# A change to a kernel

A Trainium2 kernel in Tile for eight cores. Each change is traced through the code before it is run; then its result is given, and at the end why.

## The inputs

From the reference program:

~~~python
kernel_name = 'mk_recurrent_d1_jaxref_r4_f56dfe'
_drawn_inputs = setup_float32
def setup_float32(seed: int=0):
    np.random.seed(seed)
    _w = jnp.asarray
    def _L0_attn_setup():
        import jax, jax.numpy as jnp
        import numpy as np
        HEADS = 16
        key = jax.random.key(0)
        ks = jax.random.split(key, 5)
        B, T, D = (2, 512, 512)
        s = 0.02
        return {'x': jax.random.normal(ks[0], (B, T, D), dtype=jnp.float32), 'Wq': jax.random.normal(ks[1], (D, D), dtype=jnp.float32) * s, 'Wk': jax.random.normal(ks[2], (D, D), dtype=jnp.float32) * s, 'Wv': jax.random.normal(ks[3], (D, D), dtype=jnp.float32) * s, 'Wo': jax.random.normal(ks[4], (D, D), dtype=jnp.float32) * s}
    _L0_attn_in = _L0_attn_setup()
    def _L0_ffn_setup():
        import jax, jax.numpy as jnp
        import numpy as np
        LN_EPS = 1e-05
        Q_EPS = 1e-05
        def ternary_quantize(w):
            scale = jnp.mean(jnp.abs(w))
            return jnp.clip(jnp.round(w / (scale + Q_EPS)), -1.0, 1.0)
        def layernorm(x, gamma, beta):
            mu = jnp.mean(x, axis=-1, keepdims=True)
            var = jnp.mean(jnp.square(x - mu), axis=-1, keepdims=True)
            return (x - mu) * jax.lax.rsqrt(var + LN_EPS) * gamma + beta
        key = jax.random.key(0)
        k_x, k_w = jax.random.split(key)
        B, S, D_IN, D_OUT = (4, 512, 512, 512)
        x = jax.random.normal(k_x, (B, S, D_IN), dtype=jnp.float32)
        std = np.sqrt(2.0 / D_OUT).astype(np.float32)
        weight = jax.random.normal(k_w, (D_OUT, D_IN), dtype=jnp.float32) * std
        bias = jnp.zeros((D_OUT,), dtype=jnp.float32)
        ln_gamma = jnp.ones((D_IN,), dtype=jnp.float32)
        ln_beta = jnp.zeros((D_IN,), dtype=jnp.float32)
        return {'x': x, 'weight': weight, 'bias': bias, 'ln_gamma': ln_gamma, 'ln_beta': ln_beta}
    _L0_ffn_in = _L0_ffn_setup()
    _d = {'L0_attn_x': _L0_attn_in['x'], 'L0_attn_Wq': _L0_attn_in['Wq'], 'L0_attn_Wk': _L0_attn_in['Wk'], 'L0_attn_Wv': _L0_attn_in['Wv'], 'L0_attn_Wo': _L0_attn_in['Wo'], 'L0_ffn_weight': _L0_ffn_in['weight'], 'L0_ffn_bias': _L0_ffn_in['bias'], 'L0_ffn_ln_gamma': _L0_ffn_in['ln_gamma'], 'L0_ffn_ln_beta': _L0_ffn_in['ln_beta']}
    _x0 = _d['L0_attn_x']
    _d['L0_attn_x'] = jax.random.normal(jax.random.fold_in(jax.random.key(0), 1), (2, 2048, 512), dtype=_x0.dtype)
    del _x0
    return _d
def setup_float32(seed=0):
    import zlib
    import numpy as np
    out = dict(_drawn_inputs(seed))
    spreads = {'L0_ffn_bias': (0.0, 0.8), 'L0_ffn_ln_gamma': (1.0, 0.6), 'L0_ffn_ln_beta': (0.0, 0.8)}
    factors = {'L0_attn_Wq': 8.0, 'L0_attn_Wk': 8.0}
    for name, (base, spread) in spreads.items():
        noise = np.random.default_rng([zlib.crc32(name.encode()), seed]).standard_normal(out[name].shape)
        drawn = base * np.exp(spread * noise) if base else spread * noise
        out[name] = jnp.asarray(drawn.astype(out[name].dtype))
    for name, factor in factors.items():
        out[name] = (out[name] * factor).astype(out[name].dtype)
    return out
def setup_inputs():
    return {k: jnp.asarray(v).astype(jnp.bfloat16) for k, v in setup_float32(0).items()}
~~~

## The kernel

This version passes the check below.

~~~python
from concourse import bass, mybir
from concourse.replica_groups import get_cc_xor_peer_info
ACT = mybir.ActivationFunctionType
OP = mybir.AluOpType
BF = mybir.dt.bfloat16
F32 = mybir.dt.float32
ENG = mybir.EngineType
N_CORES = 8
GROUPS = [list(range(N_CORES))]
T = 2048
D = 512
P = 128
NT = T // P
DH = 32
VW = 4 * DH
SCALE = 1.0 / (T ** 0.5)
EPS = 1e-5
CHUNKS = [(0, 256), (256, 512), (768, 512), (1280, 512), (1792, 256)]
OWN_TILES = [[0, 4], [1], [2], [3]]
W = 256
NS = T // W
def input_shard_spec():
    eight = ("core_a", "core_b", "hbm")
    return {
        "L0_attn_x": ("core_a", None, None),
        "L0_attn_Wq": (None, eight),
        "L0_attn_Wk": (None, eight),
        "L0_attn_Wv": (None, eight),
    }
def kernel(tc, ins, outs):
    nc = tc.nc
    x, out = ins["L0_attn_x"], outs[0]
    pid = nc.sync.partition_id()
    grp = nc.sync.snap(pid % 4)
    with (
        tc.sbuf_pool(name="const", bufs=1) as cst,
        tc.sbuf_pool(name="data", bufs=1) as dat,
        tc.sbuf_pool(name="work", bufs=2) as wrk,
        tc.sbuf_pool(name="probs", bufs=12) as prb,
        tc.sbuf_pool(name="hold", bufs=7) as hld,
        tc.psum_pool(name="ps_s", bufs=3) as ps_s,
        tc.psum_pool(name="ps_a", bufs=1) as ps_a,
        tc.psum_pool(name="ps_m", bufs=1) as ps_m,
    ):
        def bank(shape, dt, name):
            return ps_m.tile(shape, dt, name=name, tag="bank")
        def evac(on_act, dst, src):
            if on_act:
                nc.scalar.copy(dst, src)
            else:
                nc.vector.tensor_copy(dst, src)
        def own_of(i):
            k = next(k for k, m in enumerate(OWN_TILES) if i in m)
            r0 = sum(CHUNKS[m][1] // 4 for m in OWN_TILES[k] if m < i)
            return k, r0, CHUNKS[i][1] // 4
        xown = [dat.tile([P, D], BF, name=f"xown{k}") for k in range(4)]
        ends = x[:, :, :].rearrange("o (q r) d -> (o q) r d", r=256)[0:8:7, bass.ds(grp * 64, 64), :]
        nc.sync.dma_start(out=xown[0][:], in_=ends)
        for i in (1, 2, 3):
            t0, w = CHUNKS[i]
            src = x[0:1, t0:t0 + w, :][:, bass.ds(grp * P, P), :].rearrange("o p d -> (o p) d")
            nc.sync.dma_start(out=xown[i][:], in_=src)
        wsb = {}
        for name in ("Wk", "Wq", "Wv"):
            w = cst.tile([P, 4, 64], BF, name=f"w_{name}")
            nc.scalar.dma_start(out=w[:], in_=ins[f"L0_attn_{name}"][:, :].rearrange("(k p) c -> p k c", p=P))
            wsb[name] = w
        fw = cst.tile([P, 4, D], BF, name="fw")
        nc.sync.dma_start(out=fw[:], in_=ins["L0_ffn_weight"][:, :].rearrange("(k p) c -> p k c", p=P))
        wo = cst.tile([P, 4, D], BF, name="wo")
        gb = cst.tile([8, P], BF, name="gb")
        brow = cst.tile([1, D], BF, name="brow")
        def late_loads():
            nc.sync.dma_start(out=gb[0:4, :], in_=ins["L0_ffn_ln_gamma"][:].rearrange("(k p) -> k p", p=P))
            nc.sync.dma_start(out=gb[4:8, :], in_=ins["L0_ffn_ln_beta"][:].rearrange("(k p) -> k p", p=P))
            nc.sync.dma_start(out=brow[:], in_=ins["L0_ffn_bias"][:].rearrange("(o d) -> o d", o=1))
            nc.sync.dma_start(out=wo[:], in_=ins["L0_attn_Wo"][:, :].rearrange("(k p) c -> p k c", p=P))
        half = cst.tile([P, 4], F32, name="half")
        nc.gpsimd.memset(half[:], -0.5)
        idn = cst.tile([P, P], BF, name="idn")
        nc.gpsimd.memset(idn[:], 1.0)
        nc.gpsimd.affine_select(out=idn[:], in_=idn[:], pattern=[[-1, P]], base=0, channel_multiplier=1,
                                compare_op=OP.is_equal, fill=0.0)
        ones = cst.tile([1, P], BF, name="ones")
        nc.vector.memset(ones[:], 1.0)
        warm = cst.tile([1, 1], F32, name="warm")
        nc.scalar.activation(warm[:], half[0:1, 0:1], ACT.Exp)
        V = cst.tile([P, NT, VW], BF, name="V")
        fil = cst.tile([P, D], BF, name="fil")
        nc.vector.memset(fil[:], 0.0)
        ones_f = cst.tile([P, P], F32, name="ones_f")
        after = cst.tile([P, NT], BF, name="after")
        one = cst.tile([P, DH], BF, name="one")
        zero = cst.tile([P, D], BF, name="zero")
        vsum = cst.tile([P, NT], F32, name="vsum")
        def late_constants():
            nc.gpsimd.memset(ones_f[:], 1.0)
            nc.gpsimd.memset(one[:], 1.0)
            nc.gpsimd.memset(vsum[:], 0.0)
            nc.gpsimd.iota(after[:], pattern=[[-1, NT]], base=NT - 1, channel_multiplier=0,
                           allow_small_or_imprecise_dtypes=True)
        def spin(n):
            ps = bank([P, D], F32, "spin")
            for _ in range(n):
                nc.tensor.matmul(ps[:], lhsT=fil[:, 0:P], rhs=fil[:], start=True, stop=True)
        stt = [cst.tile([P, 6], F32, name=f"st{k}") for k in range(4)]
        mv = [cst.tile([P, 2], F32, name=f"mv{k}") for k in range(4)]
        rs = [cst.tile([P, 1], F32, name=f"rs{k}") for k in range(4)]
        xn = [dat.tile([P, D], BF, name=f"xn{k}") for k in range(4)]
        xoT = [dat.tile([P, 4, P], BF, name=f"xoT{k}") for k in range(4)]
        def stats(k):
            nc.vector.bn_stats(stt[k][:], xown[k][:])
            nc.vector.bn_aggr(mv[k][:], stt[k][:])
            nc.vector.tensor_scalar_add(rs[k][:], mv[k][:, 1:2], EPS)
            nc.gpsimd.tensor_tensor(rs[k][:], rs[k][:], half[:, 0:1], op=OP.pow)
        def norm(k):
            nc.vector.tensor_scalar(xn[k][:], xown[k][:], mv[k][:, 0:1], rs[k][:, 0:1], OP.subtract, OP.mult)
        def tr_own(k):
            tp = bank([P, 4, P], BF, "tp")
            for d in range(4):
                nc.tensor.transpose(tp[:, d, :], xn[k][:, d * P:(d + 1) * P], idn[:])
            yield 0.3
            evac(k < 2, xoT[k][:], tp[:])
        def send(dst, src, **pattern):
            cc, sems = link
            sem = sems.pop(0)
            inc = cc.remote_dma_broadcast_einops(dst, src, remote_sem=sem, **pattern)
            cc.wait_inc(sem, inc, acquire=[dst])
        def gather(got, rows):
            cc, sems = link
            sem = sems.pop(0)
            for arm in tc.SwitchCoreId([ENG.Pool], n=128):
                rank = arm.logical % N_CORES
                to = [get_cc_xor_peer_info(arm.logical ^ rank ^ r, r, node_id_4=arm.node_id_4) for r in range(N_CORES)]
                if rank:
                    cc.remote_dma(got[rows, rank, :], got[rows, 0, :], remote_sem=sem, pid=to[rank].peer_pid,
                                  routing_id=to[rank].peer_routing_id, dma_engine_mask=to[rank].peer_dma_mask)
                else:
                    total = sum(bin(to[r].peer_dma_mask).count("1") for r in range(1, N_CORES))
                    cc.wait_inc(sem, total, acquire=[got[rows, :, :]])
        xg = [dat.tile([P, N_CORES, 4, w // 4], BF, name=f"xg{i}") for i, (t0, w) in enumerate(CHUNKS)]
        def share(i):
            k, r0, n = own_of(i)
            send(xg[i][:], xoT[k][:, :, r0:r0 + n], repeat="R p k f -> S p R k f")
        qT, kT = {}, {}
        def place(c):
            i = next(i for i, (t0, w) in enumerate(CHUNKS) if t0 <= c * W < t0 + w)
            n = CHUNKS[i][1] // 4
            return i, (c * W - CHUNKS[i][0]) // n, W // n
        def proj_kq(c, name, ps=None, on_act=False):
            i, g0, ng = place(c)
            if ps is None:
                ps = bank([P, W], F32, "proj")[:]
            pz = ps.rearrange("p (g f) -> p g f", g=ng)
            for k in range(4):
                for b in range(2):
                    nc.tensor.matmul(pz[64 * b:64 * b + 64, :, :], lhsT=wsb[name][:, k, :],
                                     rhs=xg[i][:, 4 * b + g0:4 * b + g0 + ng, k, :], start=k == 0, stop=k == 3,
                                     tile_position=(0, 64 * b), skip_group_check=True)
                yield W * 0.00055
            to = kT if name == "Wk" else qT
            to[c] = dat.tile([P, W], BF, name=f"{name}{c}")
            evac(on_act, to[c][:], ps)
        def proj_v(j):
            i, g0, ng = place(j // 2)
            per = ng // 2
            n = P // per
            ps = bank([P, 2, 64], F32, "vps")
            for b in range(2):
                for k in range(4):
                    for u in range(per):
                        g = g0 + (j % 2) * per + u
                        nc.tensor.matmul(ps[u * n:(u + 1) * n, b, :], lhsT=xg[i][:, 4 * b + g, k, :],
                                         rhs=wsb["Wv"][:, k, :], start=k == 0, stop=k == 3,
                                         tile_position=(0, u * n), skip_group_check=True)
                yield 0.16
            nc.vector.tensor_scalar_mul(V[:, j, :], ps[:].rearrange("p b e -> p (b e)"), 0.5)
        mine = [dat.tile([64, 2, w], BF, name=f"mine{i}") for i, (t0, w) in enumerate(CHUNKS)]
        acc, probs, held = {}, {}, {}
        def make_bins(c):
            full = [(j, 0, W) for j in range(2 * c)]
            bins = [[(2 * c, 0, W), (2 * c + 1, P, W - P)]]
            return bins + [full[k:k + 2] for k in range(0, len(full), 2)]
        BINS = [make_bins(c) for c in range(NS)]
        def scores(c, q):
            t0 = c * W
            b = BINS[c][q]
            sc = [ps_s.tile([P, 2, 512], F32, name="sc") for h in range(2)]
            at = 0
            for (j, off, n) in b:
                for g in range(4):
                    r = slice(32 * g, 32 * g + 32)
                    nc.tensor.matmul(sc[g % 2][:, g // 2, at:at + n], lhsT=kT[j // 2][r, j % 2 * P:(j % 2 + 1) * P],
                                     rhs=qT[c][r, off:off + n], start=True, stop=True,
                                     tile_position=(32 * g, 0))
                at += n
            for h in range(2):
                pt = prb.tile([P, 2, 512], BF, name="pt")
                nc.scalar.activation(pt[:, :, 0:at], sc[h][:, :, 0:at], ACT.Exp, scale=SCALE)
                at2 = 0
                for (j, off, n) in b:
                    if j * P >= t0:
                        d = pt[:, :, at2:at2 + P]
                        nc.gpsimd.affine_select(out=d, in_=d, pattern=[[0, 2], [1, P]], base=0,
                                                channel_multiplier=-1, compare_op=OP.is_ge, fill=1.0)
                    at2 += n
                probs[c, q, h] = pt
        def values(c, q):
            b = BINS[c][q]
            last = q == len(BINS[c]) - 1
            if q == 0:
                acc[c] = ps_a.tile([P, 2, W], F32, name="acc")
            ps = acc[c]
            if q == 0:
                for g in range(4):
                    nc.tensor.matmul(ps[32 * g:32 * g + 32, 1, :], lhsT=one[:],
                                     rhs=after[:, 2 * c:2 * c + 2].unsqueeze(2).broadcast_to([P, 2, P]),
                                     start=True, stop=False, tile_position=(0, 32 * g), skip_group_check=True)
            pts = [probs.pop((c, q, h)) for h in range(2)]
            at = 0
            for z, (j, off, n) in enumerate(b):
                for part in range(2):
                    for g in range(4):
                        nc.tensor.matmul(ps[32 * g:32 * g + 32, part, off:off + n],
                                         lhsT=one[:] if part else V[:, j, g * DH:(g + 1) * DH],
                                         rhs=pts[g % 2][:, g // 2, at:at + n], start=False,
                                         stop=last and z == len(b) - 1,
                                         tile_position=(0, 32 * g), skip_group_check=True)
                at += n
            if last:
                if c == NS - 1:
                    finished("sums", *(f"s{e}" for e in range(NS - 1)))
                    for a in range(2):
                        invert(c, acc[c], a)
                        normalise(c, acc[c], a)
                    swap(c)
                else:
                    held[c] = hld.tile([P, 2, W], F32, name="held")
                    nc.vector.tensor_copy(held[c][:], acc.pop(c)[:])
        recvs = [dat.tile([P, N_CORES, w // 4], BF, name=f"recv{i}") for i, (t0, w) in enumerate(CHUNKS)]
        gots = [dat.tile([P, N_CORES, D], BF, name=f"got{k}") for k in range(4)]
        rec = {}
        def invert(c, src, a):
            if a == 0:
                rec[c] = wrk.tile([P, W], F32, name="rec")
            t = slice(a * P, (a + 1) * P)
            nc.vector.reciprocal(rec[c][:, t], src[:, 1, t])
        def normalise(c, src, a):
            i = place(c)[0]
            at = c * W - CHUNKS[i][0] + a * P
            j = 2 * c + a
            for b in range(2):
                r = slice(64 * b, 64 * b + 64)
                nc.vector.scalar_tensor_tensor(mine[i][:, b, at:at + P], src[r, 0, a * P:(a + 1) * P], vsum[r, j:j + 1],
                                         rec[c][r, a * P:(a + 1) * P], op0=OP.add, op1=OP.mult)
        def swap(c):
            i = place(c)[0]
            t0, w = CHUNKS[i]
            if (c + 1) * W == t0 + w:
                send(recvs[i][0:64, :, :], mine[i][:].rearrange("p b (g f) -> p (b g) f", f=w // 4), rearrange="R p S f -> S p R f")
        def release(c):
            finished("sums")
            h = held.pop(c)
            for a in range(2):
                invert(c, h, a)
                yield
            i = place(c)[0]
            at = c * W - CHUNKS[i][0]
            o = h[:, 0, :].rearrange("p (a t) -> p a t", t=P)
            nc.gpsimd.tensor_tensor(o, o, vsum[:, 2 * c:2 * c + 2].unsqueeze(2).broadcast_to([P, 2, P]), OP.add)
            for b in range(2):
                r = slice(64 * b, 64 * b + 64)
                nc.gpsimd.tensor_tensor(mine[i][:, b, at:at + W], h[r, 0, :], rec[c][r, :], OP.mult)
            swap(c)
        def tile_sums():
            ps = bank([P, NT], F32, "vs")
            for m in range(NT - 1, 0, -1):
                for g in range(4):
                    nc.tensor.matmul(ps[32 * g:32 * g + 32, 0:m], lhsT=V[:, m, g * DH:(g + 1) * DH], rhs=one[:, 0:m],
                                     start=m == NT - 1, stop=m == 1, tile_position=(0, 32 * g), skip_group_check=True)
            yield 1.0
            nc.vector.tensor_copy(vsum[:, 0:NT - 1], ps[:, 0:NT - 1])
        wqT = cst.tile([P, 4, D], BF, name="wqT")
        wgT = cst.tile([P, 4, D], BF, name="wgT")
        gbT = cst.tile([P, 8], F32, name="gbT")
        betaB = cst.tile([P, 4, P], BF, name="betaB")
        bias2 = cst.tile([P, D], F32, name="bias2")
        wqn = cst.tile([P, 4, D], BF, name="wqn")
        tot = cst.tile([P, 1], F32, name="tot")
        cc2 = cst.tile([P, 4], F32, name="cc2")
        fwf = fw[:].rearrange("p k c -> p (k c)")
        def weight_sum():
            nc.scalar.activation(wqn[:].rearrange("p k c -> p (k c)"), fwf, ACT.Abs, accum_out=tot[:])
        thr = cst.tile([P, 2], F32, name="thr")
        def threshold():
            ps = bank([P, 1], F32, "totp")
            nc.tensor.matmul(ps[:], lhsT=ones_f[:], rhs=tot[:], start=True, stop=True)
            c = 0.5 / (D * D)
            nc.vector.tensor_scalar(thr[:, 0:1], ps[:], c, 0.5 * EPS, OP.mult, OP.add)
            nc.vector.tensor_scalar(thr[:, 1:2], ps[:], -c, -0.5 * EPS, OP.mult, OP.add)
            yield
        def quantize(k):
            finished("thr")
            lo = wrk.tile([P, D], BF, name="lo")
            nc.vector.tensor_scalar(lo[:], fw[:, k, :], thr[:, 1:2], None, OP.is_lt)
            nc.vector.scalar_tensor_tensor(wqn[:, k, :], fw[:, k, :], thr[:, 0:1], lo[:], op0=OP.is_gt, op1=OP.subtract)
            yield
        def gate_terms():
            tg = bank([P, 8], BF, "tg")
            nc.tensor.transpose(tg[:], gb[:], idn[0:8, 0:8])
            yield
            nc.vector.tensor_copy(gbT[:], tg[:])
        def gate_scales():
            finished("gt")
            nc.vector.tensor_copy(betaB[:], gbT[:, 4:8].unsqueeze(2).broadcast_to([P, 4, P]))
            den = cst.tile([P, 4], F32, name="den2")
            for k in range(4):
                nc.vector.tensor_scalar(den[:, k:k + 1], mv[k][:, 1:2], 1.0 + EPS, EPS * EPS, OP.mult, OP.add)
            nc.vector.reciprocal(den[:], den[:])
            for k in range(4):
                nc.vector.scalar_tensor_tensor(cc2[:, k:k + 1], mv[k][:, 1:2], EPS, den[:, k:k + 1],
                                               op0=OP.add, op1=OP.mult)
            root = cst.tile([P, 4], F32, name="root")
            nc.gpsimd.memset(root[:], 0.5)
            nc.gpsimd.tensor_tensor(cc2[:], cc2[:], root[:], op=OP.pow)
            yield
        def quant_tr(k):
            finished(f"qz{k}", "gt")
            tp = bank([P, D], BF, "tp")
            for a in range(4):
                nc.tensor.transpose(tp[:, a * P:(a + 1) * P], wqn[:, a, k * P:(k + 1) * P], idn[:])
            yield 0.3
            nc.vector.tensor_copy(wqT[:, k, :], tp[:])
            nc.vector.tensor_scalar(wgT[:, k, :], wqT[:, k, :], gbT[:, k:k + 1], None, OP.mult)
        def gate_bias(z):
            finished("gs", *(f"qt{k}" for k in range(4)))
            cols = slice(z * 256, (z + 1) * 256)
            ps = bank([P, 256], F32, "bps")
            nc.tensor.matmul(ps[:], lhsT=ones[:], rhs=brow[:, cols], start=True, stop=False)
            for k in range(4):
                nc.tensor.matmul(ps[:], lhsT=betaB[:, k, :], rhs=wqT[:, k, cols], start=False, stop=k == 3)
            yield 0.5
            nc.vector.tensor_copy(bias2[:, cols], ps[:])
        gate = [cst.tile([P, D], F32, name=f"gate{k}") for k in range(4)]
        hs = {}
        def make_gate(a, z):
            finished(f"gb{z}")
            cols = slice(z * 256, (z + 1) * 256)
            ps = bank([P, 256], F32, "hps")
            for k in range(4):
                nc.tensor.matmul(ps[:], lhsT=xoT[a][:, k, :], rhs=wgT[:, k, cols], start=k == 0, stop=k == 3)
            yield 0.5
            if z == 0:
                hs[a] = wrk.tile([P, D], F32, name="h")
            nc.vector.scalar_tensor_tensor(hs[a][:, cols], ps[:], cc2[:, a:a + 1], bias2[:, cols], op0=OP.mult, op1=OP.add)
            if z:
                th = wrk.tile([P, D], F32, name="th")
                nc.scalar.activation(th[:], hs[a][:], ACT.Tanh, scale=0.5)
                def last():
                    nc.vector.scalar_tensor_tensor(gate[a][:], th[:], 1.0, hs[a][:], op0=OP.add, op1=OP.mult)
                    yield
                side(state["now"] + 2, f"gate{a}", last)
        def deliver(i, z):
            t0, w = CHUNKS[i]
            own, r0, n = own_of(i)
            rows = slice(r0, r0 + n)
            cols = slice(z * 256, (z + 1) * 256)
            recv, got = recvs[i], gots[own]
            finished(f"g{own}1", f"gate{own}", *(f"s{c}" for c in range((t0 + w) // W) if c < NS - 1))
            if z == 0:
                nc.vector.tensor_copy(recv[64:P, 0::2, :], recv[0:64, 1::2, :])
            ps = bank([P, 256], F32, "ops")
            for k in range(4):
                nc.tensor.matmul(ps[rows, :], lhsT=recv[:, 2 * k, :], rhs=wo[:, k, cols], start=k == 0, stop=k == 3,
                                 tile_position=(0, r0), skip_group_check=True)
            yield 0.5
            sg = wrk.tile([P, 256], F32, name="sg")
            nc.vector.tensor_tensor(sg[rows, :], ps[rows, :], gate[own][rows, cols], OP.mult)
            nc.vector.tensor_tensor(got[rows, 0, cols], sg[rows, :], xown[own][rows, cols], OP.add)
            if z == 0:
                return
            gather(got, rows)
            for b in range(2):
                dst = out[b, t0:t0 + w, :].rearrange("(g i) d -> i g d", g=4)
                nc.sync.dma_start(out=dst, in_=got[rows, 4 * b:4 * b + 4, :])
        order = [(c, q) for c in range(NS) for q in range(len(BINS[c]))]
        tasks, sides, done, state = [], [], set(), {"now": 0, "cur": None}
        def task(at, name, f, *a):
            tasks.append((name, at, f, a))
        def side(at, name, f, *a):
            sides.append((name, at, f, a))
        def piece():
            t = next((t for t in tasks if t[1] <= state["now"]), None)
            if t:
                tasks.remove(t)
                for _ in t[2](*t[3]):
                    pass
                done.add(t[0])
        def side_piece():
            if state["cur"] is None:
                t = next((t for t in sides if t[1] <= state["now"]), None)
                if t is None:
                    return
                sides.remove(t)
                state["cur"] = t[0], t[2](*t[3])
            name, gen = state["cur"]
            try:
                next(gen)
            except StopIteration:
                done.add(name)
                state["cur"] = None
        def finished(*names):
            for n in names:
                if n in done:
                    continue
                t = next((t for t in tasks if t[0] == n), None)
                if t:
                    tasks.remove(t)
                    for _ in t[2](*t[3]):
                        pass
                    done.add(n)
                    continue
                if state["cur"]:
                    for _ in state["cur"][1]:
                        pass
                    done.add(state["cur"][0])
                    state["cur"] = None
                    if n in done:
                        continue
                t = next(t for t in sides if t[0] == n)
                sides.remove(t)
                for _ in t[2](*t[3]):
                    pass
                done.add(n)
        def run(*gens):
            for g in gens:
                for _ in g:
                    pass
        for j in range(4):
            task(0, f"v{j}", proj_v, j)
        for n in ("Wk", "Wq"):
            task(1, f"{n}2", proj_kq, 2, n)
        for j in (4, 5):
            task(1, f"v{j}", proj_v, j)
        for c in (3, 4):
            for n in ("Wk", "Wq"):
                task(3, f"{n}{c}", proj_kq, c, n)
        for j in (6, 7, 8, 9):
            task(4, f"v{j}", proj_v, j)
        task(5, "thr", threshold)
        for k in range(4):
            side(6, f"qz{k}", quantize, k)
        for c in (5, 6):
            for n in ("Wk", "Wq"):
                task(6, f"{n}{c}", proj_kq, c, n)
        for j in range(10, 16):
            task(7, f"v{j}", proj_v, j)
        task(8, "sums", tile_sums)
        task(8, "gt", gate_terms)
        side(11, "gs", gate_scales)
        for c, z in enumerate((9, 9, 9, 12, 17, 23, 30)):
            side(z, f"s{c}", release, c)
        for k in range(4):
            task(11, f"qt{k}", quant_tr, k)
        for z in range(2):
            task(12, f"gb{z}", gate_bias, z)
        for n in ("Wk", "Wq"):
            task(13, f"{n}7", proj_kq, 7, n)
        for i in range(4):
            for z in range(2):
                task((13, 14, 17, 19)[i], f"g{i}{z}", make_gate, i, z)
            for z in range(2):
                task((16, 18, 23, 34)[i], f"d{i}{z}", deliver, i, z)
        queue = []
        def attend():
            c, q = queue.pop(0)
            for j in {j for j, _, _ in BINS[c][q]}:
                finished(f"v{j}")
            values(c, q)
        link = [None, None]
        shared = [t[:] for t in (*xg, *recvs, *gots)]
        with (
            tc.manual_schedule(engines={ENG.PE, ENG.DVE, ENG.Activation, ENG.Pool}),
            tc.collective(replica_groups=GROUPS, shared_outs=shared, sems=15) as cc,
        ):
            link[:] = cc, list(cc.sems)
            late_constants()
            spin(14)
            stats(0)
            stats(1)
            norm(0)
            run(tr_own(0))
            share(0)
            norm(1)
            run(tr_own(1))
            share(1)
            spin(7)
            stats(2)
            stats(3)
            norm(2)
            norm(3)
            run(proj_kq(0, "Wk", ps_s.tile([P, 2, 512], F32, name="sc")[:, 0, 0:W], True),
                proj_kq(0, "Wq", ps_a.tile([P, 2, W], F32, name="acc")[:, 0, :]), tr_own(2))
            share(2)
            late_loads()
            for z, (c, q) in enumerate(order):
                state["now"] = z
                if z == 3:
                    nc.vector.memset(zero[:], 0.0)
                    for g in gots:
                        nc.sync.dma_start(out=g[:, 1:N_CORES, :], in_=zero[:].unsqueeze(1).broadcast_to([P, N_CORES - 1, D]))
                if z == 9:
                    for g in gots:
                        nc.vector.memset(g[:, 1, 0:1], 0.0)
                if q == 0 and c > 1:
                    finished(f"Wk{c}")
                    finished(f"Wq{c}")
                scores(c, q)
                queue.append((c, q))
                if z == 0:
                    weight_sum()
                    run(proj_kq(1, "Wk", ps_s.tile([P, 2, 512], F32, name="sc")[:, 0, 0:W]),
                        proj_kq(1, "Wq", ps_a.tile([P, 2, W], F32, name="acc")[:, 0, :]), tr_own(3))
                    share(3)
                    share(4)
                    continue
                piece()
                side_piece()
                if len(queue) > 2:
                    attend()
                piece()
            while queue:
                piece()
                side_piece()
                attend()
            finished(*(t[0] for t in tasks + sides))
            run(deliver(4, 0), deliver(4, 1))
~~~

## The check

Each version is built for the chip and then run in the instruction-level simulator with its race detector on. The run must end, and the outputs must be finite and agree with the reference within bounds. A version can fail by a data race, a semaphore race, a deadlock, NaN or inf, wrong values, a read of memory that it has not written, or a refusal by the build. The simulator fills memory that was never written with NaN and refuses most reads of bytes that still belong to an earlier tile. Tile gives a tile its slot at its first write; tiles of one tag take their slots in the order in which the code first writes them, while other ready work may be reordered; a deadlock over slots is found when the kernel is built.

## Change 1, to the kernel above

~~~diff
--- before.py
+++ after.py
@@ -239,7 +239,7 @@
                     nc.vector.tensor_copy(held[c][:], acc.pop(c)[:])
         recvs = [dat.tile([P, N_CORES, w // 4], BF, name=f"recv{i}") for i, (t0, w) in enumerate(CHUNKS)]
         gots = [dat.tile([P, N_CORES, D], BF, name=f"got{k}") for k in range(4)]
-        rec = {}
+        rec, sent = {}, {}
         def invert(c, src, a):
             if a == 0:
                 rec[c] = wrk.tile([P, W], F32, name="rec")
@@ -257,6 +257,7 @@
             i = place(c)[0]
             t0, w = CHUNKS[i]
             if (c + 1) * W == t0 + w:
+                sent[i] = state["now"]
                 send(recvs[i][0:64, :, :], mine[i][:].rearrange("p b (g f) -> p (b g) f", f=w // 4), rearrange="R p S f -> S p R f")
         def release(c):
             finished("sums")
@@ -351,10 +352,10 @@
                 nc.tensor.matmul(ps[:], lhsT=xoT[a][:, k, :], rhs=wgT[:, k, cols], start=k == 0, stop=k == 3)
             yield 0.5
             if z == 0:
-                hs[a] = wrk.tile([P, D], F32, name="h")
+                hs[a] = dat.tile([P, D], F32, name=f"h{a}")
             nc.vector.scalar_tensor_tensor(hs[a][:, cols], ps[:], cc2[:, a:a + 1], bias2[:, cols], op0=OP.mult, op1=OP.add)
             if z:
-                th = wrk.tile([P, D], F32, name="th")
+                th = dat.tile([P, D], F32, name=f"th{a}")
                 nc.scalar.activation(th[:], hs[a][:], ACT.Tanh, scale=0.5)
                 def last():
                     nc.vector.scalar_tensor_tensor(gate[a][:], th[:], 1.0, hs[a][:], op0=OP.add, op1=OP.mult)
@@ -386,11 +387,11 @@
         order = [(c, q) for c in range(NS) for q in range(len(BINS[c]))]
         tasks, sides, done, state = [], [], set(), {"now": 0, "cur": None}
         def task(at, name, f, *a):
-            tasks.append((name, at, f, a))
+            tasks.append((name, at if callable(at) else lambda: at, f, a))
         def side(at, name, f, *a):
             sides.append((name, at, f, a))
         def piece():
-            t = next((t for t in tasks if t[1] <= state["now"]), None)
+            t = next((t for t in tasks if t[1]() <= state["now"]), None)
             if t:
                 tasks.remove(t)
                 for _ in t[2](*t[3]):
@@ -466,11 +467,14 @@
             task(12, f"gb{z}", gate_bias, z)
         for n in ("Wk", "Wq"):
             task(13, f"{n}7", proj_kq, 7, n)
+        def arrived(i):
+            return lambda: sent[i] + 5 if i in sent and f"gate{own_of(i)[0]}" in done else len(order)
+        for i in range(4):
+            for z in range(2):
+                task(arrived(i), f"d{i}{z}", deliver, i, z)
         for i in range(4):
             for z in range(2):
                 task((13, 14, 17, 19)[i], f"g{i}{z}", make_gate, i, z)
-            for z in range(2):
-                task((16, 18, 23, 34)[i], f"d{i}{z}", deliver, i, z)
         queue = []
         def attend():
             c, q = queue.pop(0)
~~~

### Trace

1. Hunks in order.
 - H1: adds the Python dict `sent`.
 - H2: `swap` records `sent[i] = state["now"]`.
 - H3: `h` and `th`, [128,512] F32, leave `wrk` (2 slots per tag) for `dat` under names `h{a}`, `th{a}`.
 - H4: `task` stores a callable time, and `piece` calls it.
 - H5: the `d{i}{z}` tasks for i 0..3 get time `arrived(i)` and stand before the `g` tasks in the list.
 - Banks, operands and semaphore code are not edited.

2. Callable times. `lambda: at` closes over the parameter of one `task` call, so each task keeps its own number. `finished` unpacks neither `t[1]` nor calls it; `side_piece` still compares the plain numbers of `side`. `arrived` tests `i in sent` before it reads `sent[i]`, so no KeyError arises there.

3. New list order. Could `deliver` force `g{own}1` before `g{own}0`, so that `hs[a]` is missing? That needs a run of the schedule. `BINS[c]` has c+1 bins, so `order` has 36 steps, with c starting at z = 0,1,3,6,10,15,21,28. From z=1 each step runs two pieces.
 - z1..z3: v0,v1; v2,v3; forced Wk2,Wq2, then v4,v5.
 - z4,z5: Wk3,Wq3; Wk4,Wq4.
 - z6: v6,v7, with `thr` forced by `quantize(0)`. z7: v8,v9.
 - z8,z9: Wk5,Wq5; Wk6,Wq6. z10..z12: v10 to v15.
 - z13: sums, gt. z14,z15: qt0..qt3. z16: gb0,gb1. z17: Wk7,Wq7.
 - z18: g00,g01. z19: g10,g11. z20: g20,g21. z21: g30,g31.
 Every g pair is thus done by z21, provided that no d is eligible earlier. Eligibility needs `gate` in `done`, which itself needs g{own}1. The order 0 then 1 is kept.

4. Side list. `release` takes three `next` calls, the others two.
 - qz0..qz3: z6..z13. gs: z14, closed at z15.
 - s0: z16,17,18, so `sent[0]=18`. s1: z19..21. s2: z22..24, `sent[1]=24`.
 - s3: z25..27. s4: z28..30, `sent[2]=30`. s5: z31..33. s6: z34, z35 and the first trip of `while queue`, `sent[3]=35`.
 The `gate{a}` sides are appended behind s6, and at each choice an eligible s stands ahead of them. `gate0` starts only in the second trip of `while queue`. It is not yet in `done` when the last `piece()` is called. Hence no d runs in the loop; all eight run in the final `finished(...)`. The intent of early delivery is missed, but that is speed.

5. The final `finished`. `tasks + sides` is a new list, so removals do not disturb the iteration. d00 is removed and run; its own `finished` finds g01 done, then `gate0` in neither `done` nor `tasks`. `state["cur"]` holds gate0, suspended at its yield and not executing, so it is drained and added. gate1..gate3 are found in `sides`. All s names are done by `values(7, last)`. No `next` without a match and no re-entered generator occurs. A side's own `finished` asks only for thr, gt or sums, whose bodies call no `finished`.

6. Does every send have its data before it is made? s0 at z16 follows `values(0,0)` at z2; s4 at z28 follows its last bin (index 14), attended at z16; s6 at z34 follows index 27, attended at z29. `held[c]` exists each time, and seven `hld` slots cover c=0..6. `rec` takes two slots in order c=0..7; each is read within its own release (that of c=7 within `values`) before the one after next is written.

7. h and th over the long gap. The four gates now complete at the tail while all four h/th pairs have been written by z21. With two slots per tag, h2 would wait for a read of h0 that DVE issues much later behind it. The diff gives each its own tile, so `hs[a]` and `th` of all four stay live together, and `last` reads the pair closed over in its own call. `hs[a]` gets columns 0:256 at z=0 and 256:512 at z=1, before the Tanh and before `last`. No unwritten bytes are read.

8. Space in bytes per partition, padded to 32.
 - cst: 1536+4096+4096+256+1024 = 11008; half, idn, ones, warm 576; V 4096; fil, ones_f, after, one, zero, vsum 2720; st/mv/rs 384; wqT, wgT, gbT, betaB, bias2, wqn 15392; tot, cc2, thr, den2, root 160; gate 8192. Sum 42528.
 - dat: xown, xn, xoT 12288; xg 32768; k/q 8192; mine 8192; recv 8192; gots 32768; h, th 16384. Sum 118784.
 - wrk: rec, lo, sg at 1024 each, twice: 6144. prb 24576. hld 14336.
 Total 206368. The Trainium skill's SBUF page gives about 208 KiB usable, which leaves about 6,500. It fits.

9. PSUM. Only tag "bank" serves the moved work. Each `deliver` runs to its end before another task, so "ops" tiles are taken and read (DVE `sg`) one after another. DVE's read of `ps[rows,:]` is on a bank that PE has finished through Tile's dependency. `ps_a` holds acc[7], read before `swap(7)`, and nobody claims it afterwards. No ring of slots appears.

10. Cross-core order. Could a peer's gather land in `got` before the zero DMA or the memset? The memset `g[:, 1, 0:1]` at z=9 overlaps the zero DMA's bytes and is ahead of s0's `reciprocal` in the DVE queue, which the Trainium skill calls strict FIFO. The Pool multiply depends on that reciprocal, and the send on it. A peer's `deliver(i)` reads `recvs[i]`, acquired only after all eight sends. So my zeroing precedes every peer gather, now with more distance.

11. Deadlock over engines. PE first waits on recv 0 after swap(7) on every core; all five swap sends are issued ahead of any deliver, so none of them stands behind a wait on `recv`. Semaphores: 5 shares, 5 swaps, 5 gathers = 15 = `sems=15`, popped in the same order on every core because the schedule does not depend on rank. Each operation has its own semaphore, so back-to-back gathers cannot fill each other's counts.

12. `got` rows. d0 writes got0 rows 0:64 and deliver(4) rows 64:128; gather and output DMA of d0 touch rows 0:64 only. The local copy to `recv[64:P, 0::2]` stays off the remotely written rows 0:64 and occurs once, at z=0 of each chunk.

13. Weighing. The riskiest access is the late read of `th`/`hs` in `last`, closed by `th = dat.tile([P, D], F32, name=f"th{a}")` and its `h{a}` twin; next is space, closed by the sum. How the builder handles five gathers at the tail is not shown, but their dependencies are complete. Forecast: the version should pass, with all deliveries at the tail.

Verdict before the run: it passes the check (chance of passing: 87 in 100).

### Result

The version passed the check.

## Why change 1 passed

A near version deadlocked:

~~~text
concourse.bass_interp.DeadlockException: Deadlock detected!
Tile h_1552 (needed by I-1553, InstTensorScalarPtr from kernel.py::356) is waiting for a slot of tag 'h' (without tag= or offset=, a tile's tag is its name) of pool 'work' (bufs=2); all of that tag's slots are held by h_1455, h_1505.
Tile hps_1571 (needed by I-1572, InstMatmult from kernel.py::352) is waiting for a slot of tag 'bank' of pool 'ps_m' (bufs=1); all of that tag's slots are held by hps_1547.
If the tiles on a line above must be live at the same time, raise bufs= for their tag or give some of them another tag.
[cut]
~~~

From that version to this one:

~~~diff
--- before.py
+++ after.py
@@ -353,8 +353,8 @@
             yield 0.5
             if z == 0:
-                hs[a] = wrk.tile([P, D], F32, name="h")
+                hs[a] = dat.tile([P, D], F32, name=f"h{a}")
             nc.vector.scalar_tensor_tensor(hs[a][:, cols], ps[:], cc2[:, a:a + 1], bias2[:, cols], op0=OP.mult, op1=OP.add)
             if z:
-                th = wrk.tile([P, D], F32, name="th")
+                th = dat.tile([P, D], F32, name=f"th{a}")
                 nc.scalar.activation(th[:], hs[a][:], ACT.Tanh, scale=0.5)
                 def last():
~~~

The place most easily broken is the long life of `hs[a]` and `th`. The engines under `tc.manual_schedule` include DVE, so its instructions keep the order in which the code writes them. The g tasks write `h` for a = 0, 1, 2, 3 at z = 18 to 21. The side `gate{a}`, which reads `h` and `th` last, stands behind s0 to s6. Only gate0 starts before the final `finished(...)`, in the second trip of `while queue`.

With `wrk.tile(..., name="h")` and two slots, the third `h` needs the first one's slot. The read that frees it, in `last`, stands behind that very write on DVE. The message shows this: `h_1552` waits while `h_1455` and `h_1505` hold both slots of tag 'h'. The line on `hps_1571` follows from it: `hps_1547` keeps the only 'bank' slot because the DVE instruction due to read it is I-1553, the blocked one.

`dat.tile([P, D], F32, name=f"h{a}")` and its `th{a}` twin give all four gates their own tiles, so no write waits for a slot. `th` had the same two-slot limit; its deadlock alone was not run. In the first kernel each `deliver` pair followed its `make_gate` pair, and its `finished(..., f"gate{own}", ...)` freed the slots in time. The rule comes from the code and the message.

On a chip. No chip run of this version is shown, and a pass in the simulator leaves that open.

The trace in hindsight. The forecast was right. Step 7 decided it, on the schedule worked out in steps 3 and 4: all four h/th pairs are written by z21, and the gates complete only at the tail. The near version's message confirms the wait of the third `h` on the first. The sum in step 8 recounts to 206368 bytes, and the accepted build settles that space suffices. The pass also settles, for the simulator, step 13's doubt about the gathers at the tail, which rested on unseen handling by the builder.

To carry over. When a change postpones the last reader of a tile past later writes of the same tag on an engine kept in program order, count how many tiles of that tag are live at once against `bufs`, and check that the freeing read is not queued behind the write that waits for it.
